# A change to a kernel

A Trainium2 kernel in raw Bass. Each change is traced through the code before it is run; then its result is given, and at the end why.

## The inputs

The reference program's inputs, by name, type and shape:

~~~text
x: float32 [4, 256, 256]
ctx_2048: float32 [4, 256, 256]
mask_BxS2_bk0: bool [4, 256]
L0_attn_Wq: float32 [256, 2048]
L0_attn_bq: float32 [2048]
L0_attn_Wk: float32 [256, 512]
L0_attn_bk: float32 [512]
L0_attn_Wv: float32 [256, 512]
L0_attn_bv: float32 [512]
L0_attn_Wo: float32 [2048, 256]
L0_attn_bo: float32 [256]
L0_ffn_c_fc: float32 [256, 1024]
L0_ffn_c_proj: float32 [256, 1024]
L1_attn_w_q: float32 [256, 256]
L1_attn_w_k: float32 [256, 256]
L1_attn_w_v: float32 [256, 256]
L1_attn_w_o: float32 [256, 256]
L1_xattn_wq: float32 [256, 256]
L1_xattn_bq: float32 [256]
L1_xattn_wkv: float32 [512, 256]
L1_xattn_bkv: float32 [512]
L1_xattn_wp: float32 [256, 256]
L1_xattn_bp: float32 [256]
L1_ffn_w1: float32 [1024, 256]
L1_ffn_b1: float32 [1024]
L1_ffn_w2: float32 [256, 1024]
L1_ffn_b2: float32 [256]
L2_attn_Wq: float32 [256, 256]
L2_attn_Wk: float32 [64, 256]
L2_attn_Wv: float32 [64, 256]
L2_attn_Wo: float32 [256, 256]
L2_ffn_router_w: float32 [8, 256]
L2_ffn_w1: float32 [8, 256, 64]
L2_ffn_w2: float32 [8, 64, 256]
L2_ffn_w3: float32 [8, 256, 64]
L3_attn_W_in: float32 [256, 1024]
L3_attn_conv_w: float32 [512, 1, 3]
L3_attn_conv_b: float32 [512]
L3_attn_W_x: float32 [512, 160]
L3_attn_W_dt: float32 [128, 512]
L3_attn_b_dt: float32 [512]
L3_attn_A_log: float32 [512, 16]
L3_attn_D: float32 [512]
L3_attn_W_out: float32 [512, 256]
L3_xattn_ln_w: float32 [256]
L3_xattn_ln_b: float32 [256]
L3_xattn_wq: float32 [2048, 256]
L3_xattn_wq_scale: float32 []
L3_xattn_q_in_scale: float32 [256]
L3_xattn_wqx: float32 [2048, 256]
L3_xattn_wqx_scale: float32 []
L3_xattn_qx_in_scale: float32 [256]
L3_xattn_wk: float32 [1024, 256]
L3_xattn_wk_scale: float32 []
L3_xattn_k_in_scale: float32 [256]
L3_xattn_wv: float32 [1024, 256]
L3_xattn_wv_scale: float32 []
L3_xattn_v_in_scale: float32 [256]
L3_xattn_w_kv_x: float32 [2048, 256]
L3_xattn_qln_w: float32 [128]
L3_xattn_qln_b: float32 [128]
L3_xattn_kln_w: float32 [128]
L3_xattn_kln_b: float32 [128]
L3_xattn_qxln_w: float32 [128]
L3_xattn_qxln_b: float32 [128]
L3_xattn_kxln_w: float32 [128]
L3_xattn_kxln_b: float32 [128]
L3_xattn_wproj: float32 [256, 4096]
L3_xattn_proj_w_scale: float32 []
L3_xattn_proj_in_scale: float32 []
L3_xattn_proj_smooth: float32 [4096]
L3_ffn_norm_w: float32 [256]
L3_ffn_router_w: float32 [32, 256]
L3_ffn_w1: float32 [32, 256, 256]
L3_ffn_w2: float32 [32, 128, 256]
L3_ffn_sg: float32 [256, 256]
L3_ffn_su: float32 [256, 256]
L3_ffn_sd: float32 [256, 256]
~~~

## The kernel

This version passes the check below. Parts that the changes do not touch are left out, as marked.

~~~python
from contextlib import ExitStack
import numpy as np
import concourse.bass as bass
from concourse import mybir
F32 = mybir.dt.float32
BF16 = mybir.dt.bfloat16
F16 = mybir.dt.float16
I32 = mybir.dt.int32
I16 = mybir.dt.int16
U8 = mybir.dt.uint8
ALU = mybir.AluOpType
ACT = mybir.ActivationFunctionType
AX = mybir.AxisListType
B, S, D, NT = 4, 256, 256, 8
# ... lines 15 to 21 left out
    at, out = 0, {}
# ... lines 23 to 31 left out
PL, PCOLS = param_layout(PARAMS)
WEIGHTS = [("Wq0", 4096), ("Wk0", 1024), ("Wv0", 1024), ("Wo0", 4096), ("cfc", 2048), ("cproj", 2048),
# ... lines 34 to 37 left out
           ("e1", 1024), ("e3", 1024), ("e2", 1024),
           ("Win", 2048), ("Wx", 896), ("Wdt", 512), ("Wout", 1024),
           ("wq3", 4096), ("wqx3", 4096), ("wk3", 2048), ("wv3", 2048), ("wkx3", 2048), ("wvx3", 2048),
           ("wproj", 8192), ("m1", 16384), ("m2", 8192), ("sg", 512), ("su", 512), ("sd", 512), ("ctxT", 2048)]
NORMS = {0: ("K", 0, True), 1: ("K", 19440, False), 2: ("W", 2048, False), 3: ("W", 4096, True), 4: ("W", 6656, False),
# ... lines 43 to 49 stand in the diff
    def __init__(self, sem, base):
        self.sem, self.base, self.count = sem, base, 0
class Signals:
    LASTING = ("w ", "even norm", "odd norm", "stage done", "params", "more params", "constants", "steps", "out")
    def __init__(self, nc, ctx):
        self.nc, self.ctx, self.made, self.idle = nc, ctx, {}, []
    def __getitem__(self, name):
        if name not in self.made:
            sem, base = self.idle.pop() if self.idle and not name.startswith("soft ") else (
                self.ctx.enter_context(self.nc.semaphore(f"s{len(self.made)}_" + name.replace(" ", "_"))), 0)
            self.made[name] = Signal(sem, base)
        return self.made[name]
    def up(self, name, n=1):
        self[name].count += n
        return self[name].sem, n
# ... lines 65 to 68 left out
class Engine:
    def __init__(self, e, own):
        self.e, self.own, self.n, self.passed = e, own.sem, 0, {}
    def wait_ge(self, signal, value):
        sem, base = (self.own, 0) if signal is self.own else (signal.sem, signal.base)
        if value > 0 and base + value > self.passed.get(sem.name, 0):
            self.passed[sem.name] = base + value
            self.e.wait_ge(sem, base + value)
    def step(self, made):
        self.n += 1
        return self.n
class Area:
    def __init__(self, mem, at, end):
        self.mem, self.at, self.end = mem, at, end
    def new(self, *shape, dt=F32):
        n = int(np.prod(shape))
        n = n if dt in (F32, I32) else (n + 1) // 2
        a = self.mem[:, self.at:self.at + n]
        self.at += n
        assert self.at <= self.end, (self.at, self.end)
        if dt != F32:
            a = a.bitcast(dt)
        if len(shape) == 2:
            a = a.rearrange("p (a b) -> p a b", b=shape[1])
        if len(shape) == 3:
            a = a.rearrange("p (a b c) -> p a b c", b=shape[1], c=shape[2])
        return a
    def ring(self, n, *shape, dt=F32):
        return [self.new(*shape, dt=dt) for _ in range(n)]
class Base:
    def __init__(self, mem, dram, out, sig):
        self.X, self.C, self.Cb, self.Z, self.W, self.K = mem[0:6]
        self.PS, self.dram, self.out, self.sig = mem[6], dram, out, sig
# ... lines 102 to 104 left out
        self.wat = {}
        at = 0
        for name in ("Wk0", "Wv0", "Wq0", "Wo0", "cfc", "cproj", "wq1", "wk1", "wv1", "wo1",
                     "wq1x", "wk1x", "wv1x", "wp1x", "w11", "w21"):
            at = self.place(name, at)
        self.place("ctxT", 0)
        at = 0
# ... lines 112 to 120 stand in the diff
    def x(self, t):
        return self.X[:, t * 256:(t + 1) * 256]
    def p(self, name):
        at, n = PL[name]
        return self.C[:, at:at + n]
    def w(self, name):
        at, n = self.wat[name]
        return self.W[:, at:at + n]
    def wk(self, name, k):
# ... lines 130 to 135 stand in the diff
    def normr(self):
        return self.W[:, 10240:10496]
    def expert(self, x):
        at = x * 768
        return self.W[:, at:at + 768]
    def load_expert(self, d, x):
        s, name = self.expert(x), f"w expert {x}"
        d.e.dma_start(s[:, 0:512], self.dram["m1"][:, x * 512:(x + 1) * 512]).then_inc(*self.sig.up(name, 16))
        d.e.dma_start(s[:, 512:768], self.dram["m2"][:, x * 256:(x + 1) * 256]).then_inc(*self.sig.up(name, 16))
    def expert_loaded(self, eng, x):
        eng.wait_ge(self.sig[f"w expert {x}"], 32)
class Norm:
    def __init__(self, g, n):
        self.g, self.sig = g, g.sig
        area, at, self.turned = NORMS[n]
        mem, zat = g.W if area == "W" else g.K, 48 + 72 * (n % 2)
        self.name = "even norm" if n % 2 == 0 else "odd norm"
        self.base = 8 * sum(1 for m in NORMS if m < n and m % 2 == n % 2)
        self.tbase = 8 * sum(1 for m in NORMS if m < n and m % 2 == n % 2 and NORMS[m][2])
        self.xn = mem[:, at:at + (512 if self.turned else 2048)].rearrange("p (t d) -> p t d", d=256)
        self.xnT = mem[:, at + 512:at + 2560].rearrange("p (k n) -> p k n", k=2) if self.turned else None
        self.st, self.mv, self.rs = (g.Z[:, zat + a:zat + a + m].rearrange("p (t c) -> p t c", t=8)
                                     for a, m in ((0, 48), (48, 16), (64, 8)))
# ... lines 159 to 200 left out
def chain_int8_rows(v, dst, src, am, sc, rc, signal):
    e = v.e
    v.step(e.tensor_reduce(am, src, AX.X, ALU.max, apply_absolute_value=True).then_inc(v.own, 1))
# ... lines 204 to 210 left out
    e.tensor_scalar(dst, dst, RND, sc, ALU.subtract, ALU.mult).then_inc(*signal)
class WeightWork:
    TERNARY = (("cfc", 1e-5), ("cproj", 1e-5), ("w11", 1e-8), ("w21", 1e-8))
    def __init__(self, g, a):
        self.g, self.sig = g, g.sig
        self.lanes = a.new(4104)
        self.tmp, self.dst = a.new(2048, dt=BF16), a.new(2048, dt=BF16)
        self.f_tmp, self.f_sum, self.f_am, self.f_rc = a.new(512), a.new(512), a.new(16), a.new(16)
        self.small = a.new(12)
        g.tern = {}
        for i, (name, _) in enumerate(self.TERNARY):
            g.tern[name] = (g.w(name)[:, 0:1024].bitcast(BF16), g.Z[:, 2 + 4 * i + 1:2 + 4 * i + 2])
    def z(self, i):
        return (self.g.Z[:, 2 + 4 * i + c:3 + 4 * i + c] for c in range(3))
    def sp(self, d):
        L, sig = self.lanes, self.sig
        for n in range(4):
            d.wait_ge(sig["lane sum"], n)
            d.e.dma_start(L[0:16, 1:4097], self.g.dram["lanes"][:, n * 4096:(n + 1) * 4096]).then_inc(*sig.up("lanes in", 16))
# ... lines 230 to 235 stand in the diff
        L, sig, C = self.lanes, self.sig, self.g.C
        for _ in range(6):
# ... lines 238 to 244 left out
        for _ in range(2 + 4 * 3):
# ... lines 246 to 259 left out
        sig = self.sig
        for _ in range(8 + 2 + 4 * 3):
# ... lines 262 to 272 left out
    def dve(self, v):
        g, sig, L, e = self.g, self.sig, self.lanes, v.e
# ... lines 275 to 317 left out
            e.scalar_tensor_tensor(self.dst, w, half, self.tmp, ALU.is_gt, ALU.subtract).then_inc(*sig.up("ternary"))
# ... lines 319 to 329 left out
        cv = L[:, 0:2048].rearrange("p (g n) -> p g n", n=128)
# ... lines 331 to 333 left out
        e.tensor_reduce(rc, cv, AX.X, ALU.max, apply_absolute_value=True).then_inc(*sig.up("ctx part"))
# ... lines 335 to 343 left out
        for _ in range(4):
            yield
        v.wait_ge(sig["ctx scaled"], 1)
# ... lines 347 to 349 left out
    def pool(self, p):
        sig, L, e = self.sig, self.lanes, p.e
        for _ in range(8):
            yield
        for i in range(4):
            part, tot, half = self.z(i)
            if i:
                yield
                p.wait_ge(sig["ternary part"], i)
                e.partition_all_reduce(tot, part, 128, bass.bass_isa.ReduceOp.add).then_inc(*sig.up("ternary sum"))
# ... lines 360 to 362 left out
        for _ in range(8):
            yield
        cv, sv = (L[:, c:c + 2048].rearrange("p (g n) -> p g n", n=128) for c in (0, 2048))
        yield
        yield
        p.wait_ge(sig["ctx part"], 1)
        e.partition_all_reduce(self.f_am, self.f_rc, 128, bass.bass_isa.ReduceOp.max).then_inc(*sig.up("ctx max"))
        yield
# ... lines 371 to 376 stand in the diff
        self.g, self.sig, self.ps = g, g.sig, g.ps
        keep = Area(g.K, 21500, WKCOLS)
        g.ctxq, g.swc = keep.new(2048, dt=BF16), keep.new(16)
# ... lines 380 to 389 stand in the diff
        xnT, base = g.norms[0].xnT, g.norms[0].tbase
        work = self.work.pe(t, ps[7])
        for s in range(-self.LEAD, self.N + 30):
            if 0 <= s < self.N:
                G, i, bk = s // 4, s % 4, ps[s % 2]
                Q, K = self.Q[G % 3], self.Kt[G % 3]
# ... lines 396 to 398 left out
                e.matmul(bk[:, 256:512], Q[:, i, 128:256], K, start=True, stop=True).then_inc(*sig.up("l0 scores"))
            if 0 <= s + self.LEAD < self.N and (s + self.LEAD) % 4 != 3:
                G, j = divmod(s + self.LEAD, 4)
                b, kv = divmod(G, 4)
                xT = [xnT[:, k, b * 256:(b + 1) * 256] for k in range(2)]
                t.wait_ge(sig["even norm xnT"], base + 2 * b + 2)
                if j == 0:
# ... lines 406 to 414 left out
                    m.then_inc(*sig.up("l0 unit"))
# ... lines 416 to 433 left out
            if 0 <= s - 4 < self.N:
                n = s - 4
                V, T = self.V[n // 4 % 4], self.T[n % 3]
# ... lines 437 to 458 left out
        g, sig, ps, e = self.g, self.sig, self.ps, v.e
        bq, bk, bv = g.p("bq0"), g.p("bk0"), g.p("bv0")
        sc = float(1.0 / np.sqrt(np.float32(128.0)))
        nx, work = g.norms[1], self.work.dve(v)
# ... lines 463 to 513 left out
    def act(self, a):
        g, sig, ps, e = self.g, self.sig, self.ps, a.e
        work = self.work.act(a)
        for s in range(-self.LEAD, self.N + 30):
# ... lines 518 to 524 left out
            if 0 <= s - 2 < self.N:
                n = s - 2
# ... lines 527 to 532 stand in the diff
        g, sig, e = self.g, self.sig, p.e
        nx, work = g.norms[1], self.work.pool(p)
        for s in range(-self.LEAD, self.N + 30):
# ... lines 536 to 542 left out
            if 0 <= s < self.N:
                P, st = self.P[s % 4], self.st[s % 5]
                p.wait_ge(sig["l0 inverse"], s + 1)
# ... lines 546 to 551 stand in the diff
    PHASES = 14
    def __init__(self, g):
        self.g, self.sig, self.ps = g, g.sig, g.ps
        a = Area(g.K, 0, 19440)
        self.ax, self.rx, self.sx, self.mul = a.new(16), a.new(16), a.new(16), a.new(NT, 4)
        self.v, self.t, self.s = a.ring(3, 256), a.ring(3, 256), a.ring(3, 256)
        self.q, self.qT = a.ring(3, 256, dt=BF16), a.ring(3, 2, 128, dt=BF16)
        self.xT, self.r32 = a.ring(3, 3, 2, 128, dt=BF16), a.ring(2, 256)
        self.rr, self.rq, self.rqT = a.ring(4, 1024), a.ring(3, 1024, dt=BF16), a.ring(3, 8, 128, dt=BF16)
        self.xm = a.new(NT, 4)
        self.wv = g.ctxq.rearrange("p (k b n) -> p k b n", k=2, b=B)
        (c1, self.s1), (c2, self.s2) = g.tern["cfc"], g.tern["cproj"]
        self.c1, self.c2 = c1.rearrange("p (k n) -> p k n", k=2), c2.rearrange("p (k n) -> p k n", k=8)
    def steps(self):
        for step in range(NT + self.PHASES - 1):
            for t in range(max(0, step - self.PHASES + 1), min(NT, step + 1)):
                yield t, step - t
    def sp(self, d):
        self.g.load(d, "ctxT")
    def pe(self, t):
        g, sig, ps, e = self.g, self.sig, self.ps, t.e
        for i, ph in self.steps():
# ... lines 574 to 591 left out
            elif ph == 5:
                T = self.xT[i % 3]
# ... lines 594 to 616 left out
    def dve(self, v):
        g, sig, ps, e = self.g, self.sig, self.ps, v.e
# ... lines 619 to 630 left out
        for i, ph in self.steps():
            x = g.x(i)
            if ph == 0:
                V, T, U, Q = self.v[i % 3], self.t[i % 3], self.s[i % 3], self.q[i % 3]
# ... lines 635 to 691 left out
        g, sig, ps, e = self.g, self.sig, self.ps, a.e
        for i, ph in self.steps():
# ... lines 694 to 717 left out
        g, sig, e = self.g, self.sig, p.e
# ... lines 719 to 726 left out
        for i, ph in self.steps():
# ... lines 728 to 735 left out
class SmallHeads:
    LEAD = 3
    def __init__(self, g, a, spare):
        self.g, self.sig, self.ps = g, g.sig, g.ps
        self.per = self.PER // 4
        self.N = B * self.per
# ... lines 742 to 745 left out
        self.quads, self.rows, self.rowsT, self.inv = a.ring(6, 256), a.ring(3, 256), a.ring(2, 2, 128), a.ring(2, 16)
        self.M, self.rest = a.ring(2, 2, 4, 2), a.ring(2, 16)
# ... lines 748 to 752 left out
        at = []
# ... lines 754 to 762 left out
        self.plan, self.number, self.made_rest, rest = {}, {}, {}, 0
        for u, (q, kind, n, c) in enumerate(sorted(at, key=lambda x: x[0])):
# ... lines 765 to 770 left out
        for u, (q, kind, b, c) in enumerate(units):
# ... lines 772 to 784 left out
    def up(self, name):
        return self.sig.up("heads " + name)
# ... lines 787 to 949 left out
    def part(self, u, kind, b, c, n):
        to = self.LEVELS[kind][n][0]
        if to == "hi":
            return self.hi[u % 3]
        if to == "mid":
            return self.hi[3]
        return (self.Q if kind == "q" else self.K)[b % self.SETS][to][:, c:c + 2, :].rearrange("p a n -> p (a n)")
    def copy_parts(self, eng, q, who):
        for u, kind, b, c, n in self.units.get(q, ()):
# ... lines 959 to 994 left out
        v.wait_ge(self.s("rest"), self.made_rest.get(("flip", tile - 3, 0), 0))
# ... lines 996 to 1046 left out
        e, M, rest, Mq = p.e, self.M[n % 2], self.rest[n % 2], self.Mq[n % 2]
# ... lines 1048 to 1065 left out
                    e.tensor_copy(to, left).then_inc(*self.up("parts"))
# ... lines 1067 to 1073 left out
    def parts(self, b, c, r, probabilities):
        Q, K = self.Q[b % self.SETS], self.K[b % self.SETS]
# ... lines 1076 to 1080 left out
class L1Attn(SmallHeads):
# ... lines 1082 to 1084 left out
    LEVELS = {"q": [("hi", "act", "low"), (0, "dve", "low"), (1, "act", None)],
              "k": [(0, "act", "high"), (1, "dve", "all"), (2, "act", None)], "v": [("v", "act", None)]}
    SCALE = 0.25
    def __init__(self, g):
        a = Area(g.K, 0, WKCOLS)
        super().__init__(g, a, a)
        self.Q = [[a.new(4, 256, dt=BF16) for _ in range(2)] for _ in range(self.SETS)]
        self.K = [[a.new(4, 256, dt=BF16) for _ in range(3)] for _ in range(self.SETS)]
        self.R = a.ring(2, 256, dt=BF16)
    def sp(self, d):
        pass
# ... lines 1096 to 1105 left out
class L1Cross(SmallHeads):
# ... lines 1107 to 1109 left out
    LEVELS = {"q": [("hi", "act", "low"), (0, "dve", "low"), (1, "act", None)],
              "k": [(0, "act", "high"), (1, "dve", "all"), (2, "act", None)], "v": [("v", "dve", None)]}
    SCALE = 0.25
    def __init__(self, g):
        a, spare = Area(g.K, 0, WKCOLS), Area(g.W, 10752, 14336)
        self.wqv = spare.new(2, 512)
        super().__init__(g, a, spare)
        self.quantised = spare.ring(2, 256)
        self.xqT = a.new(2, 1024)
        self.am, self.ax = a.new(NT, 3), a.new(3, NT)
        self.Q = [[a.new(4, 256, dt=BF16) for _ in range(2)] for _ in range(self.SETS)]
        self.staged = a.ring(3, 256)
        self.K = [[a.new(4, 256, dt=BF16) for _ in range(3)] for _ in range(self.SETS)]
        self.R = a.ring(2, 256, dt=BF16)
    def sp(self, d):
        pass
# ... lines 1126 to 1152 left out
    def act(self, a):
        g = self.g
        for r in range(2):
            m = a.e.activation(self.wqv.rearrange("p k (h r d) -> p (k h) r d", r=2, d=16)[:, :, r, :],
                               g.w("wq1x").rearrange("p (k h d) -> p (k h) d", k=2, d=16), ACT.Copy)
        m.then_inc(*self.up("prepared"))
        for i in range(NT):
            a.wait_ge(self.s("x turned"), i + 1)
            a.e.activation(self.xqT[:, :, i * 128:(i + 1) * 128], self.ps[i % 2][:, 0:256].rearrange("p (k n) -> p k n", k=2),
                           ACT.Copy).then_inc(*self.up("x kept"))
        super().act(a)
    def pool(self, p):
        for i in range(NT):
            p.wait_ge(self.g.sig[self.g.norms[4].name + " xn"], self.g.norms[4].base + NT)
            p.e.tensor_tensor(self.g.x(i), self.g.x(i), self.g.p("bp1"), ALU.add).then_inc(*self.up("biased"))
        super().pool(p)
# ... lines 1169 to 1173 left out
        v.wait_ge(self.s("rest"), self.made_rest.get(("flip", tile - 2, 0), 0))
# ... lines 1175 to 1203 left out
class L1Ffn:
    PHASES = 14
    def __init__(self, g):
        self.g, self.sig, self.ps = g, g.sig, g.ps
        a = Area(g.K, 0, 20020)
        self.st, self.sc = a.new(NT, 2, 16), a.new(NT, 2, 4)
        self.r1, self.rq, self.rqT = a.ring(2, 256), a.ring(3, 256, dt=BF16), a.ring(3, 2, 128, dt=BF16)
        self.rh, self.rt = a.ring(4, 1024), a.ring(3, 1024)
        self.rg, self.rgT = a.ring(3, 1024, dt=BF16), a.ring(3, 8, 128, dt=BF16)
        (w1, self.s1), (w2, self.s2) = g.tern["w11"], g.tern["w21"]
        self.w1, self.w2 = w1.rearrange("p (k n) -> p k n", k=2), w2.rearrange("p (k n) -> p k n", k=8)
    def steps(self):
        for step in range(NT + self.PHASES - 1):
            for t in range(max(0, step - self.PHASES + 1), min(NT, step + 1)):
                yield t, step - t
    def sp(self, d):
        for name in ("wq2", "wk2", "wv2", "wo2"):
            self.g.load(d, name)
    def pe(self, t):
        g, sig, ps, e = self.g, self.sig, self.ps, t.e
        t.wait_ge(sig["w ternary"], 64)
        for i, ph in self.steps():
# ... lines 1226 to 1255 left out
    def dve(self, v):
        g, sig, ps, e = self.g, self.sig, self.ps, v.e
        xn = g.norms[5].xn
        for i, ph in self.steps():
            s0, s1, c0, c1 = self.st[:, i, 0, :], self.st[:, i, 1, :], self.sc[:, i, 0, :], self.sc[:, i, 1, :]
            H, T = self.rh[i % 4], self.rt[i % 3]
# ... lines 1262 to 1316 left out
        g, sig, ps, e = self.g, self.sig, self.ps, a.e
        for i, ph in self.steps():
# ... lines 1319 to 1338 left out
        g, sig, e = self.g, self.sig, p.e
        for i, ph in self.steps():
# ... lines 1341 to 1355 left out
class L2Attn(SmallHeads):
# ... lines 1357 to 1359 left out
    LEVELS = {"q": [("hi", "act", "odd"), (0, "dve", "odd"), (1, "act", None)],
              "k": [("hi", "act", "half"), (0, "dve", "first"), ("mid", "act", "first"), ("last", "act", None)],
              "v": [("v", "act", None)]}
    SCALE = float(1.0 / np.sqrt(np.float32(8.0)))
    def __init__(self, g):
        a = Area(g.K, 0, 17460)
        super().__init__(g, a, a)
# ... lines 1367 to 1374 stand in the diff
        g.loaded(t, "wq2")
        if kind != "v":
            return self.project(t, g.wk("wq2" if kind == "q" else "wk2", 2), xnT, c, b, bank)
        for k in range(2):
            m = e.matmul(bank[:, 0:64], xnT[:, k, (2 * b + c) * 128:(2 * b + c + 1) * 128], g.wk("wv2", 2)[:, k, :],
# ... lines 1380 to 1392 left out
    def parts(self, b, c, r, probabilities):
        Q, K = self.Q[b % 2], self.K[b % 2]
        second = K[2] if probabilities else K[1]
# ... lines 1396 to 1410 left out
    def __init__(self, g):
        self.g, self.sig, self.ps = g, g.sig, g.ps
        a = Area(g.K, 0, 17460)
        self.ctx, self.cT = a.new(8, 256), a.new(2, 1024)
        self.bytes = a.new(256).bitcast(U8)
        self.m, self.mm, self.va = a.new(4, 256), a.new(4, 256), a.new(4)
        self.S, self.P, self.T, self.st = a.ring(3, 256), a.ring(3, 256), a.ring(3, 2, 128), a.new(NT, 4)
    def steps(self):
        for step in range(NT + self.PHASES - 1):
            for t in range(max(0, step - self.PHASES + 1), min(NT, step + 1)):
                yield t, step - t
    def sp(self, d):
        g, sig = self.g, self.sig
        d.e.dma_start(self.ctx.rearrange("p a b -> p (a b)"), g.dram["ctx"]).then_inc(*sig.up("l2c ctx", 16))
        d.e.dma_start(self.cT.rearrange("p a b -> p (a b)"), g.dram["ctxT"]).then_inc(*sig.up("l2c ctxT", 16))
        d.e.dma_start(self.bytes, g.dram["mask"].partition_broadcast(128)).then_inc(*sig.up("l2c mask", 16))
    def pe(self, t):
        g, sig, ps, e = self.g, self.sig, self.ps, t.e
        xnT = g.norms[7].xnT
        for i, ph in self.steps():
# ... lines 1431 to 1454 left out
        g, sig, ps, e = self.g, self.sig, self.ps, v.e
# ... lines 1456 to 1460 left out
        for i, ph in self.steps():
# ... lines 1462 to 1488 left out
        g, sig, ps, e = self.g, self.sig, self.ps, a.e
        for i, ph in self.steps():
# ... lines 1491 to 1503 left out
    def pool(self, p):
        for i, ph in self.steps():
            if ph == 6:
                self.g.norms[8].rstd(p, i)
class L2Moe:
    PAIRS = ((0, 2), (1, 3), (4, 6), (5, 7))
    def __init__(self, g):
        self.g, self.sig, self.ps = g, g.sig, g.ps
        a = Area(g.K, 2560, 20020)
        self.xb = a.new(2, 1024, dt=BF16)
        self.wb = [a.new(1024, dt=BF16) for _ in range(3)]
        self.ext, self.rep, self.m8, self.sel = a.new(NT, 14), a.new(NT, 14), a.new(NT, 8), a.new(NT, 8)
        self.ex, self.total = a.new(NT, 8), a.new(2, NT)
        self.gate, self.hT = a.new(NT, 8), a.new(4, 1024, dt=BF16)
        self.r1, self.re, self.r3 = (a.ring(8, 512, dt=BF16) for _ in range(3))
        self.ro, self.rf = a.ring(6, 512, dt=BF16), a.ring(4, 512)
# ... lines 1520 to 1527 left out
    def sp(self, d):
        pass
    def pe(self, t):
        g, sig, ps, e = self.g, self.sig, self.ps, t.e
# ... lines 1532 to 1563 left out
        g, sig, ps, e = self.g, self.sig, self.ps, v.e
# ... lines 1565 to 1603 left out
        sig, e, ext = self.sig, v.e, self.ext
# ... lines 1605 to 1614 left out
        sig, e, ext, rep = self.sig, v.e, self.ext, self.rep
# ... lines 1616 to 1635 left out
        g, sig, ps, e = self.g, self.sig, self.ps, a.e
# ... lines 1637 to 1671 left out
    def pool(self, p):
        p.e.memset(self.ext[:, :, 8:14], PAD).then_inc(*self.sig.up("l2m padded"))
        p.e.memset(self.sel[:, :, 2:8], PAD).then_inc(*self.sig.up("l2m padded"))
        for i, tile, pair in (z for n in range(28) for z in self.routed(n - 2)):
            if pair == 3:
                self.g.norms[9].rstd(p, tile)
class L3Attn:
    FIRST, N, LAST = -17, 128, 141
    FRONT, GATES, BACK = ((0, -17), (1, 9)), ((0, 32), (1, 84)), ((0, 71), (1, 133))
    def __init__(self, g):
        self.g, self.sig, self.ps = g, g.sig, g.ps
# ... lines 1683 to 1711 left out
    def sp(self, d):
        pass
    def pe(self, t):
        g, sig, ps, e = self.g, self.sig, self.ps, t.e
        Win, Wx, Wdt, Wout = g.wk("Win", 2), g.wk("Wx", 4), g.w("Wdt"), g.wk("Wout", 4)
# ... lines 1717 to 1803 left out
        g, sig, ps, e = self.g, self.sig, self.ps, v.e
# ... lines 1805 to 1853 left out
        sig, e, bc, r = self.sig, v.e, self.bc[h], self.tmp[4]
# ... lines 1855 to 1873 left out
        sig, e = self.sig, v.e
# ... lines 1875 to 1895 left out
    def act(self, a):
        g, sig, ps, e = self.g, self.sig, self.ps, a.e
# ... lines 1898 to 1902 left out
        for n in range(self.FIRST, self.LAST):
# ... lines 1904 to 1965 left out
            if n - 1 in self.spread_at:
# ... lines 1967 to 1977 left out
                e.activation(self.Crow[s % 4], ps[2][:, :], ACT.Copy).then_inc(*sig.up("m spread"))
            if 0 <= n < self.N:
# ... lines 1980 to 1984 left out
                e.activation(self.a[n % 3].rearrange("p (b n) -> p b n", b=2)[:, :, 1:256],
                             self.dt[h][:, i, :].rearrange("p (b n) -> p b n", b=2)[:, :, 1:256], ACT.Exp,
                             scale=Av[:, i, s:s + 1]).then_inc(*sig.up("m a"))
    def pool(self, p):
        sig, e = self.sig, p.e
        for xp in self.xp:
            for c in (0, 257):
                e.memset(xp[:, :, c:c + 1], 0.0).then_inc(*sig.up("m edges"))
        for a in self.a:
            for c in (0, 256):
                e.memset(a[:, c:c + 1], 0.0).then_inc(*sig.up("m edges"))
class L3Cross:
    FIRST, LEAD, N = -26, 5, 128
    PREP, FFN = (-26, 0, 32, 64), (94, 101, 108)
    ORDER = (2, 0, 3, 1)
# ... lines 2000 to 2012 stand in the diff
        self.rst, self.tok = a.ring(4, 40), a.ring(3, 512)
        self.fT = g.K[:, 2640:4688].rearrange("p (k n) -> p k n", k=2)
        order = []
        for s in range(self.FIRST, self.N + 7):
            order += [("prep", b, ph // 5) for b, ph in self.at(self.PREP, s, 10) if ph % 5 == 3]
            order += [("ffn", b, ph - 5) for b, ph in self.at(self.FFN, s, 7) if ph >= 5]
# ... lines 2019 to 2021 left out
    def at(self, starts, s, length):
        for b, start in enumerate(starts):
            if 0 <= s - start < length:
                yield b, s - start
    def unit(self, s):
        if 0 <= s < self.N:
# ... lines 2028 to 2044 stand in the diff
    def pe(self, t):
        g, sig, ps, e = self.g, self.sig, self.ps, t.e
        wproj = g.wk("wproj", 32)
        for s in range(self.FIRST, self.N + 7):
            for b, ph in self.at(self.PREP, s, 10):
                if ph % 5 == 3:
                    i = 2 * b + ph // 5
                    t.wait_ge(sig["x kept"], self.number["prep", b, ph // 5])
                    t.wait_ge(sig["x normed"], i + 1)
# ... lines 2054 to 2056 left out
            for b, ph in self.at(self.FFN, s, 7):
                if ph >= 5:
                    t.wait_ge(sig["x kept"], self.number["ffn", b, ph - 5])
                    t.wait_ge(sig["f normed"], 2 * b + ph - 4)
# ... lines 2061 to 2063 left out
            if 0 <= s < self.N:
                G, i = divmod(s, 4)
                Q, K, bk = self.Q[G % 3], self.K[G % 3], ps[s % 2]
# ... lines 2067 to 2110 left out
    def project(self, t, u, G, j):
        g, sig, e, bk = self.g, self.sig, t.e, self.ps[2 + u % 2]
        b, cross, c = G // 8, G // 4 % 2, G % 4
        xs, cx = self.xs[b % 2], self.ctx[b % 2]
# ... lines 2115 to 2118 left out
            t.wait_ge(sig["x rows"], 3 * G0 + j0 + 1)
        if j in (1, 2):
# ... lines 2121 to 2141 stand in the diff
        sc6, hw = g.p("scal"), g.p("hw")
        isq = float(1.0 / np.sqrt(np.float32(128.0)))
        e.reciprocal(self.rins, g.p("ins")).then_inc(*sig.up("x factors"))
# ... lines 2145 to 2203 left out
        sig, e = self.sig, v.e
# ... lines 2205 to 2218 left out
    def prep_norm(self, v, t, part):
        sig, e, g, u = self.sig, v.e, self.g, NT + t
        X, Y, st, mv, rs = self.X[t % 2], self.Y[t % 2], self.st2, self.mv2, self.rs2
# ... lines 2222 to 2226 left out
        elif part == 1:
            v.wait_ge(sig["n rstd"], 2 * t + 1)
            v.step(e.tensor_scalar(X, g.x(t), mv[:, t, 0:1], rs[:, t:t + 1], ALU.subtract, ALU.mult).then_inc(v.own, 1))
# ... lines 2230 to 2233 left out
        elif part == 2:
# ... lines 2235 to 2237 left out
            e.tensor_scalar(Y, X, mv[:, u, 0:1], rs[:, u:u + 1], ALU.subtract, ALU.mult).then_inc(*sig.up("x normed"))
    def prep_round(self, v, n, i, part):
# ... lines 2240 to 2246 stand in the diff
            v.step(m.then_inc(v.own, 1))
        elif part == 1:
# ... lines 2249 to 2251 left out
            v.step(e.tensor_scalar(p.bitcast(I16), y.bitcast(I16), 0x7F80, None, ALU.bitwise_and).then_inc(v.own, 1))
            v.wait_ge(v.own, v.n)
# ... lines 2254 to 2261 stand in the diff
        if part == 0:
            v.wait_ge(sig["x final"], t + 1)
# ... lines 2264 to 2266 left out
        elif part == 1:
            v.wait_ge(sig["f rstd"], t + 1)
            v.wait_ge(sig["f residual"], t - 1)
            e.tensor_scalar(A, g.x(t), mv[:, t, 0:1], rs[:, t:t + 1], ALU.subtract, ALU.mult).then_inc(*sig.up("f rows"))
        elif part == 3:
            v.wait_ge(sig["f rms"], t + 1)
            v.wait_ge(sig["x normr"], 16)
            e.scalar_tensor_tensor(Y, A, rs[:, NT + t:NT + t + 1], g.normr, ALU.mult, ALU.mult).then_inc(*sig.up("f normed"))
    def act(self, a):
        g, sig, ps, e = self.g, self.sig, self.ps, a.e
        sc6, hw = g.p("scal"), g.p("hw")
        a.wait_ge(sig["x factors"], 6)
        for s in range(self.FIRST, self.N + 7):
            for b, ph in self.at(self.PREP, s, 30):
                if ph in (3, 8):
# ... lines 2282 to 2288 stand in the diff
                    a.step(m.then_inc(a.own, 1))
# ... lines 2290 to 2303 stand in the diff
                        a.wait_ge(sig["f rows"], i + 1)
                        a.wait_ge(sig["w f stored"], 32 * b)
                        a.wait_ge(sig["x turned"], self.number["ffn", b - 1, i % 2] + 1 if b else self.number["prep", 3, 1] + 1)
                        e.activation(self.Y[i % 2], self.X[i % 2], ACT.Square,
                                     accum_out=self.st2[:, NT + i, 0:1]).then_inc(*sig.up("f squares"))
                elif ph >= 5:
                    i, u = 2 * b + ph - 5, self.number["ffn", b, ph - 5]
                    a.wait_ge(sig["x turned"], u + 1)
                    a.wait_ge(sig["x kept"], u)
                    a.wait_ge(sig["x unit"], 96)
                    e.activation(self.fT[:, :, i * 128:(i + 1) * 128], ps[5][:, 0:256].rearrange("p (k n) -> p k n", k=2),
                                 ACT.Copy).then_inc(*sig.up("x kept"))
            if 0 <= s < self.N:
                P, st = self.P[s % 3], self.st[s % 4]
# ... lines 2318 to 2322 left out
            for u, G, j in self.unit(s + self.LEAD):
                if j == 3:
                    a.wait_ge(sig["x unit"], u + 1)
                    a.wait_ge(sig["x values"], 4 * G - 8)
                    e.activation(self.V[G % 3], ps[2 + u % 2][:, :].rearrange("p (a n) -> p a n", a=2), ACT.Copy,
                                 scale=1.0 if G // 4 % 2 else sc6[:, 3:4]).then_inc(*sig.up("x v"))
            if 0 <= s - 1 < self.N:
# ... lines 2330 to 2332 left out
                e.activation(self.T[n % 2], ps[4][:, :], ACT.Copy).then_inc(*sig.up("x T"))
            if 0 <= s - 2 < self.N:
# ... lines 2335 to 2338 left out
                e.activation(self.y8[n // 2 % 2][:, n % 2 * 256:n % 2 * 256 + 256], ps[6][:, 0:256], ACT.Copy,
                             scale=self.rsm[:, c:c + 1]).then_inc(*sig.up("x smoothed"))
            for u, G, j in self.unit(s + self.LEAD - 2):
                if j < 3:
                    cross, n = G // 4 % 2, self.number["rows", G, j]
# ... lines 2344 to 2355 left out
        g, sig, e = self.g, self.sig, p.e
# ... lines 2357 to 2401 left out
        sig, e, g, u = self.sig, p.e, self.g, NT + t
# ... lines 2403 to 2420 left out
        self.g, self.sig, self.ps = g, g.sig, g.ps
        a = Area(g.K, 4688, WKCOLS)
        self.X, self.Y = a.ring(2, 256), a.ring(2, 256)
        self.st2, self.mv2, self.rs2 = a.new(2 * NT, 6), a.new(2 * NT, 2), a.new(2 * NT)
        self.fT = g.K[:, 2640:4688].rearrange("p (k n) -> p k n", k=2)
        self.consts, self.normr = a.new(ROUTE), a.new(256)
# ... lines 2427 to 2430 left out
        self.place, self.placed, self.p8 = a.new(NT, 32), a.new(NT, 32), a.new(NT, 8)
        self.slot, self.slots2, self.where = a.new(NT, 4, dt=I32), a.new(2, 32, dt=I32), a.new(2, 32, dt=F16)
        self.index, self.first, self.expert, self.gate, self.total = (a.new(64, dt=I32), a.new(64, dt=I32), a.new(2), a.new(NT, 4),
                                                                      a.new(2, NT))
# ... lines 2435 to 2852 left out
class Start:
    FIRST = ("Wk0", "Wv0", "Wq0", "Wo0", "cfc", "cproj", "wq1", "wk1", "wv1", "wo1", "wq1x", "wk1x", "wv1x", "wp1x",
             "w11", "w21")
    def __init__(self, g):
        self.g, self.sig = g, g.sig
    def sp(self, d):
        g, sig = self.g, self.sig
        xv = g.dram["x"].rearrange("(t p) d -> t p d", p=128)
        for t in range(NT):
            d.e.dma_start(g.x(t), xv[t]).then_inc(*sig.up(f"x{t} in", 16))
        n = PL["bq1"][0]
        d.e.dma_start(g.C[:, 0:n], g.dram["params"][:, 0:n]).then_inc(*sig.up("params", 16))
        for name in self.FIRST:
            g.load(d, name)
            if name == "cfc":
                d.e.dma_start(g.C[:, n:PCOLS], g.dram["params"][:, n:PCOLS]).then_inc(*sig.up("more params", 16))
# ... lines 2869 to 2881 left out
    def pool(self, p):
        p.wait_ge(self.sig["constants"], 4)
        for t in range(NT):
            self.g.norms[0].rstd(p, t)
    def pe(self, t):
        t.wait_ge(self.sig["constants"], 4)
        t.wait_ge(self.sig["params"], 16)
        for i in range(NT):
            self.g.norms[0].turn(t, i, self.g.ps[7])
    def act(self, a):
        a.wait_ge(self.sig["constants"], 4)
        a.wait_ge(self.sig["params"], 16)
        for i in range(NT):
            self.g.norms[0].keep(a, i, self.g.ps[7])
def program(nc, dram, out, first=0, last=12):
    with ExitStack() as ctx:
        mem = [ctx.enter_context(nc.sbuf_tensor(n, [128, c], dt)) for n, c, dt in
               (("X", 2048, F32), ("C", PCOLS, F32), ("Cb", 256, BF16), ("Z", 200, F32), ("W", WCOLS, F32), ("K", WKCOLS, F32))]
        mem.append(ctx.enter_context(nc.psum_tensor("ps", [128, 4096], F32)))
        sig = Signals(nc, ctx)
# ... lines 2902 to 2907 stand in the diff
        engines = {}
        for n, stage in enumerate(stages):
            done = 4 * n
            @block.sync
            def _(e):
                d = engines.setdefault("sp", Engine(e, sig["steps sp"]))
# ... lines 2914 to 2916 left out
            def _(e):
# ... lines 2918 to 2922 left out
            def _(e):
# ... lines 2924 to 2928 left out
            def _(e):
# ... lines 2930 to 2934 left out
            def _(e):
# ... lines 2936 to 2958 left out
~~~

## The check

Each version is built for the chip and then run in the instruction-level simulator with its race detector on. The run must end, and the outputs must be finite and agree with the reference within bounds. A version can fail by a data race, a semaphore race, a deadlock, NaN or inf, wrong values, a read of memory that it has not written, or a refusal by the build. The simulator fills memory that was never written with NaN and refuses most reads of bytes that still belong to an earlier tile. The race detector takes semaphore waits and drains, with what follows from them, as order. Queue order serves between TensorE's matmuls and transposes, except in the row-tile case below; on another engine it does not order a compute instruction's write after an earlier compute instruction's read, whatever the distance. It also counts as data races, when nothing orders them, two engines on one PSUM bank and 32-partition quadrant, reads included; two matmuls from different row tiles of one tiling mode into one bank and quadrant; and two Pool instructions in which different Q7 cores both read or both write the same 16 partitions, the cores being counted from each operand's start partition. A wait on an engine's compute instruction covers its earlier compute instructions. Most reads of SBUF or PSUM bytes last written under another tensor's name are refused, padding included.

## Change 1, to the kernel above

~~~diff
--- before.py
+++ after.py
@@ -43,7 +43,7 @@
          5: ("W", 8704, False), 6: ("K", 20020, True), 7: ("K", 17460, True), 8: ("K", 20020, True), 9: ("K", 0, True)}
 TOGETHER = [("cfc",), ("cproj",), ("w11",), ("w21",), ("Wk0",), ("Wv0",), ("Wq0",), ("Wo0",), ("wq1", "wk1", "wv1", "wo1"),
             ("wq1x",), ("wp1x",), ("wk1x", "wv1x"), ("ctxT",), ("wq2", "wk2", "wv2", "wo2"), ("e1", "e3", "e2"),
-            ("Win", "Wx", "Wdt", "Wout"), ("wq3", "wqx3", "wk3", "wv3", "wvx3"), ("wkx3", "wproj")]
+            ("Win", "Wx", "Wdt", "Wout"), ("wkx3", "wvx3"), ("wproj",)]
 GROUP = {name: names[0] for names in TOGETHER for name in names}
 GROUPS = {names[0]: len(names) for names in TOGETHER}
 class Signal:
@@ -112,9 +112,11 @@
         for name in ("wq2", "wk2", "wv2", "wo2"):
             at = self.place(name, at)
         at = 3200
-        for name in ("e1", "e3", "e2", "Win", "Wx", "Wdt", "Wout", "wq3", "wqx3", "wk3", "wv3", "wvx3"):
+        for name in ("e1", "e3", "e2", "Win", "Wx", "Wdt", "Wout", "wkx3", "wvx3"):
             at = self.place(name, at)
-        self.place("wkx3", self.place("wproj", 0))
+        self.place("wproj", 0)
+        self.kv_parts = self.W[:, at:at + 6144].rearrange("p (b n) -> p b n", n=768)
+        self.q_parts = [self.W[:, at + 6144 + 1536 * i:at + 7680 + 1536 * i].rearrange("p (b n) -> p b n", n=768) for i in range(2)]
     def place(self, name, at):
         self.wat[name] = (at, dict(WEIGHTS)[name])
         return at + self.wat[name][1]
@@ -130,6 +132,9 @@
         return self.w(name).rearrange("p (k n) -> p k n", k=k)
     def load(self, d, name):
         d.e.dma_start(self.w(name), self.dram[name]).then_inc(*self.sig.up("w " + GROUP[name], 16))
+    def parts_stored(self, d):
+        for i in range(3):
+            d.wait_ge(self.sig[f"w split stored {i}"], 128)
     def loaded(self, eng, name):
         eng.wait_ge(self.sig["w " + GROUP[name]], 16 * GROUPS[GROUP[name]])
     @property
@@ -230,6 +235,8 @@
         for i, (name, _) in enumerate(self.TERNARY):
             d.wait_ge(sig["ternary"], i + 1)
             d.e.dma_start(self.g.tern[name][0], self.dst).then_inc(*sig.up("w ternary", 16))
+        for _ in range(31):
+            yield
         d.wait_ge(sig["int8 turned"], 4)
         d.e.dma_start(L[:, 0:2048], self.g.dram["ctxT"]).then_inc(*sig.up("ctx in", 16))
     def pe(self, t, bank):
@@ -371,6 +378,53 @@
         yield
         p.wait_ge(sig["ctx scale"], 1)
         e.tensor_tensor(sv, cv, self.f_rc.unsqueeze(2).to_broadcast([128, 16, 128]), ALU.mult).then_inc(*sig.up("ctx scaled"))
+class SplitWeights:
+    FIRST, N = 27, 24
+    def __init__(self, g):
+        self.g, self.sig = g, g.sig
+        cfc, w11, w21 = (g.wat[name][0] + 1024 for name in ("cfc", "w11", "w21"))
+        at = ((cfc, w21), (cfc + 512, w21 + 768), (w21 + 1536, w11))
+        self.w = [g.W[:, i:i + 512] for i, _ in at]
+        self.out = [g.W[:, o:o + 768] for _, o in at]
+        self.blocks = [(("wq3", "wqx3")[x], k * 2048 + c * 512, 2 * x + k) for x in range(2) for c in range(4) for k in range(2)]
+        self.blocks += [(("wk3", "wv3")[x], k * 1024 + c * 512, 4 + 2 * x + k) for x in range(2) for k in range(2) for c in range(2)]
+    def part(self, n, i):
+        return self.out[n % 3].bitcast(BF16)[:, i * 512:(i + 1) * 512]
+    def at(self, n):
+        if 0 <= n - self.FIRST < self.N:
+            yield n - self.FIRST
+    def sp(self, d, s):
+        g, sig = self.g, self.sig
+        for n in self.at(s + 1):
+            name, c, _ = self.blocks[n]
+            d.wait_ge(sig["ternary"], 4)
+            d.wait_ge(sig["split third"], n - 2)
+            d.e.dma_start(self.w[n % 3], g.dram[name][:, c:c + 512]).then_inc(*sig.up(f"split in {n % 3}", 16))
+        for n in self.at(s - 1):
+            d.wait_ge(sig["split third"], n + 1)
+            d.e.dma_start(g.parts[n], self.out[n % 3]).then_inc(*sig.up(f"w split stored {n % 3}", 16))
+    def act(self, a, s):
+        g, sig, e = self.g, self.sig, a.e
+        for n in self.at(s):
+            w, i = self.w[n % 3], self.blocks[n][2]
+            scale = g.p("ins")[:, i:i + 1]
+            a.wait_ge(sig["more params"], 16)
+            a.wait_ge(sig[f"split in {n % 3}"], 16 * (n // 3) + 16)
+            a.wait_ge(sig[f"w split stored {n % 3}"], 16 * (n // 3))
+            a.step(e.activation(self.part(n, 0), w, ACT.Copy, scale=scale).then_inc(a.own, 1))
+            a.wait_ge(a.own, a.n)
+            e.activation(w, w, ACT.Copy, scale=scale).then_inc(*sig.up("split first"))
+        for n in self.at(s - 1):
+            a.wait_ge(sig["split rest"], n + 1)
+            e.activation(self.part(n, 1), self.w[n % 3], ACT.Copy).then_inc(*sig.up("split second"))
+    def pool(self, p, s):
+        sig, e = self.sig, p.e
+        for n in self.at(s - 1):
+            p.wait_ge(sig["split second"], n + 1)
+            e.tensor_tensor(self.part(n, 2), self.w[n % 3], self.part(n, 1), ALU.subtract).then_inc(*sig.up("split third"))
+        for n in self.at(s):
+            p.wait_ge(sig["split first"], n + 1)
+            e.tensor_tensor(self.w[n % 3], self.w[n % 3], self.part(n, 0), ALU.subtract).then_inc(*sig.up("split rest"))
 class L0Attn:
     LEAD, N = 5, 64
     def __init__(self, g):
@@ -380,10 +434,15 @@
         a = Area(g.K, 2560, 19440)
         self.work = WeightWork(g, a)
         self.work.bank = g.ps[7]
+        self.split = SplitWeights(g)
         self.P, self.T, self.st = a.ring(4, 512), a.ring(3, 512), a.ring(5, 8)
         self.Q, self.Kt, self.V, self.O = a.ring(3, 4, 256), a.ring(3, 256), a.ring(4, 256), a.ring(4, 256)
     def sp(self, d):
-        self.work.sp(d)
+        work = self.work.sp(d)
+        for s in range(-self.LEAD, self.N + 30):
+            self.split.sp(d, s)
+            if s >= 3:
+                next(work, None)
     def pe(self, t):
         g, sig, ps, e = self.g, self.sig, self.ps, t.e
         Wq, Wk, Wv, Wo = g.wk("Wq0", 2), g.wk("Wk0", 2), g.wk("Wv0", 2), g.wk("Wo0", 16)
@@ -527,6 +586,7 @@
                 a.wait_ge(sig["l0 turned"], n + 1)
                 a.wait_ge(sig["l0 values"], n - 2)
                 e.activation(self.T[n % 3], ps[2 + n % 2][:, :], ACT.Copy).then_inc(*sig.up("l0 T"))
+            self.split.act(a, s)
             if s >= 3:
                 next(work, None)
     def pool(self, p):
@@ -546,6 +606,7 @@
                 Pv = P[:, 0:512].rearrange("p (a k) -> p a k", a=2)
                 e.tensor_tensor(Pv, Pv, st[:, 4:6].unsqueeze(2).to_broadcast([128, 2, 256]),
                                 ALU.mult).then_inc(*sig.up("l0 scaled"))
+            self.split.pool(p, s)
             if s >= 3:
                 next(work, None)
 class L0Cross:
@@ -1367,8 +1428,10 @@
         self.Q = [[a.new(8, 256, dt=BF16) for _ in range(2)] for _ in range(self.SETS)]
         self.K = [[a.new(2, 256, dt=BF16) for _ in range(3)] for _ in range(self.SETS)]
     def sp(self, d):
-        for name in ("e1", "e3", "e2", "Win", "Wx", "Wdt", "Wout", "wq3", "wqx3", "wk3", "wv3", "wvx3"):
+        for name in ("e1", "e3", "e2", "Win", "Wx", "Wdt", "Wout", "wkx3", "wvx3"):
             self.g.load(d, name)
+        self.g.parts_stored(d)
+        d.e.dma_start(self.g.kv_parts, self.g.parts[16:24].rearrange("b p n -> p b n")).then_inc(*self.sig.up("w kv parts", 16))
     def unit(self, t, kind, b, c, bank):
         g, e = self.g, t.e
         xnT = g.norms[6].xnT
@@ -2000,13 +2063,13 @@
     def __init__(self, g):
         self.g, self.sig, self.ps = g, g.sig, g.ps
         a, c = Area(g.K, 2640, WKCOLS), Area(g.C, PL["bq0"][0], PL["convw"][0])
-        xs = a.new(4, 2, 256)
+        xs = a.new(4, 2, 256, dt=BF16)
         small = a.new(64)
         self.rins, self.rsm, self.wsq, self.pw, self.hws = (small[:, i:j] for i, j in ((0, 8), (8, 40), (40, 44), (44, 45), (45, 49)))
         self.X, self.Y, self.ln, self.ctx = a.ring(2, 256), a.ring(2, 256), a.new(2, 256), a.ring(2, 2, 256)
         self.st2, self.mv2, self.rs2 = a.new(2 * NT, 6), a.new(2 * NT, 2), a.new(2 * NT)
-        self.qy, self.qp, self.qo, self.qs = a.new(512, dt=BF16), a.new(512, dt=BF16), a.new(512, dt=BF16), a.new(512)
-        self.xs = [xs, a.new(4, 2, 256)]
+        self.qy, self.qp, self.qs = a.new(512, dt=BF16), a.new(512, dt=BF16), a.new(512)
+        self.xs = [xs, a.new(4, 2, 256, dt=BF16)]
         self.y8, self.p8, self.s32, self.o8 = a.ring(2, 512, dt=BF16), a.ring(2, 512, dt=BF16), c.ring(2, 512), c.ring(3, 512)
         self.Q, self.K, self.V = a.ring(3, 4, 256), a.ring(3, 2, 256), a.ring(3, 2, 256)
         self.P, self.T, self.st = a.ring(3, 512), a.ring(2, 512), a.ring(4, 8)
@@ -2028,17 +2091,25 @@
             yield (s, *divmod(s, 4))
     def sp(self, d):
         g, sig = self.g, self.sig
-        g.load(d, "wproj")
-        g.load(d, "wkx3")
-        d.e.dma_start(g.normr, g.dram["normr"]).then_inc(*sig.up("x normr", 16))
         cv = g.dram["ctxT"].rearrange("p (k n) -> p k n", k=2)
-        for b in range(B):
-            d.wait_ge(sig["x unit"], 32 * (b - 1))
-            d.e.dma_start(self.ctx[b % 2], cv[:, :, b * 256:(b + 1) * 256]).then_inc(*sig.up("x ctx", 16))
-            d.wait_ge(sig["x ctx"], 16 * b + 16)
-        for i in range(6):
-            d.wait_ge(sig["f normed"], i + 1)
-            d.e.dma_start(g.rows[i * 128:(i + 1) * 128, :], self.Y[i % 2]).then_inc(*sig.up("w f stored", 16))
+        for s in range(self.FIRST, self.N + 7):
+            for G in range(self.N // 4):
+                if s == max(4 * G - 10, self.FIRST):
+                    d.wait_ge(sig["x unit"], 4 * G - 5)
+                    d.e.dma_start(g.q_parts[G % 2], g.parts[G % 8 * 2:G % 8 * 2 + 2].rearrange("b p n -> p b n")).then_inc(
+                        *sig.up(f"x q parts {G % 2}", 16))
+            for b in range(B):
+                if s == max(32 * b - 36, self.FIRST):
+                    d.wait_ge(sig["x unit"], 32 * (b - 1))
+                    d.e.dma_start(self.ctx[b % 2], cv[:, :, b * 256:(b + 1) * 256]).then_inc(*sig.up(f"x ctx {b % 2}", 16))
+            if s == self.FIRST:
+                g.load(d, "wproj")
+                d.e.dma_start(g.normr, g.dram["normr"]).then_inc(*sig.up("x normr", 16))
+            for b, ph in self.at(self.FFN, s, 5):
+                if ph == 4:
+                    for i in (2 * b, 2 * b + 1):
+                        d.wait_ge(sig["f normed"], i + 1)
+                        d.e.dma_start(g.rows[i * 128:(i + 1) * 128, :], self.Y[i % 2]).then_inc(*sig.up("w f stored", 16))
         d.wait_ge(sig["x unit"], self.N)
         for e in range(14, 32):
             g.load_expert(d, e)
@@ -2121,21 +2192,30 @@
             t.wait_ge(sig["xs"], 4 * b + (4 if cross else 2))
         elif not cross:
             t.wait_ge(sig["xs"], 4 * b + (1 if j == 0 else 3))
-        t.wait_ge(sig["x ctx"], 16 * b + 16)
-        g.loaded(t, "wkx3")
-        g.loaded(t, "wq3")
         if j in (1, 2):
-            W = g.wk("wqx3" if cross else "wq3", 2)
+            t.wait_ge(sig[f"x q parts {G % 2}"], 16 * (G // 2) + 16)
             for k in range(2):
-                m = e.matmul(bk[:, :], xs[:, cross, k, (j - 1) * 128:j * 128], W[:, k, c * 512:(c + 1) * 512], start=k == 0,
-                             stop=k == 1)
-        else:
-            W = g.wk(("wkx3" if cross else "wk3") if j == 0 else ("wvx3" if cross else "wv3"), 2)
-            lhs = cx if cross else xs[:, 2 + j // 3, :, :]
+                W = g.q_parts[G % 2][:, k, :].bitcast(BF16)
+                for p in range(3):
+                    m = e.matmul(bk[:, :], xs[:, cross, k, (j - 1) * 128:j * 128], W[:, p * 512:(p + 1) * 512], start=k == 0 and p == 0,
+                                 stop=k == 1 and p == 2)
+        elif cross:
+            t.wait_ge(sig[f"x ctx {b % 2}"], 16 * (b // 2) + 16)
+            g.loaded(t, "wkx3")
+            W = g.wk("wkx3" if j == 0 else "wvx3", 2)
             for a in range(2):
                 for k in range(2):
-                    m = e.matmul(bk[:, a * 256:(a + 1) * 256], lhs[:, k, a * 128:(a + 1) * 128], W[:, k, c * 256:(c + 1) * 256],
+                    m = e.matmul(bk[:, a * 256:(a + 1) * 256], cx[:, k, a * 128:(a + 1) * 128], W[:, k, c * 256:(c + 1) * 256],
                                  start=k == 0, stop=k == 1)
+        else:
+            t.wait_ge(sig["w kv parts"], 16)
+            for a in range(2):
+                for k in range(2):
+                    W = g.kv_parts[:, j // 3 * 4 + 2 * k + c // 2, :].bitcast(BF16)
+                    for p in range(3):
+                        at = p * 512 + c % 2 * 256
+                        m = e.matmul(bk[:, a * 256:(a + 1) * 256], xs[:, 2 + j // 3, k, a * 128:(a + 1) * 128], W[:, at:at + 256],
+                                     start=k == 0 and p == 0, stop=k == 1 and p == 2)
         m.then_inc(*sig.up("x unit"))
     def dve(self, v):
         g, sig, ps, e = self.g, self.sig, self.ps, v.e
@@ -2240,7 +2320,7 @@
         sig, e, y, p = self.sig, v.e, self.qy, self.qp
         if part == 0:
             v.wait_ge(sig["x ln"], 2 * (n // 4) + 2)
-            v.wait_ge(sig["n rounded"], n)
+            v.wait_ge(sig["xs"], n)
             for k in range(2):
                 m = e.tensor_scalar(y[:, k * 256:(k + 1) * 256], self.ln[:, k, :], self.rins[:, 2 * i + k:2 * i + k + 1], 448.0,
                                     ALU.mult, ALU.min)
@@ -2254,8 +2334,9 @@
             e.tensor_scalar(p, p, 2.0 ** -6, 1.5 * 2.0 ** 20, ALU.max, ALU.mult).then_inc(*sig.up("n half"))
         elif part == 3:
             v.wait_ge(sig["n sum"], n + 1)
-            v.wait_ge(sig["xs"], n)
-            e.tensor_tensor(self.qo, self.qs, p, ALU.subtract).then_inc(*sig.up("n rounded"))
+            v.wait_ge(sig["x unit"], 32 * (n // 4 - 1))
+            e.tensor_tensor(self.xs[n // 4 % 2][:, i, :, :].rearrange("p k n -> p (k n)"), self.qs, p,
+                            ALU.subtract).then_inc(*sig.up("xs"))
     def ffn_norm(self, v, t, part):
         sig, e, g = self.sig, v.e, self.g
         A, Y, st, mv, rs = self.X[t % 2], self.Y[t % 2], self.st2, self.mv2, self.rs2
@@ -2282,7 +2363,7 @@
                     i, u = ph // 5, self.number["prep", b, ph // 5]
                     a.wait_ge(sig["x turned"], u + 1)
                     a.wait_ge(sig["x kept"], u)
-                    a.wait_ge(sig["n rounded"], 4 * b)
+                    a.wait_ge(sig["xs"], 4 * b)
                     for k in range(2):
                         m = e.activation(self.ln[:, k, i * 128:(i + 1) * 128], ps[5][:, k * 128:(k + 1) * 128], ACT.Identity,
                                          scale=g.p("lnw")[:, k:k + 1], bias=g.p("lnb")[:, k:k + 1])
@@ -2290,14 +2371,6 @@
                     a.wait_ge(a.own, a.n)
                     e.nop().then_inc(*sig.up("x kept"))
                     e.nop().then_inc(*sig.up("x ln"))
-                elif ph >= 10 and ph % 5 == 4:
-                    n, i = 4 * b + (ph - 10) // 5, self.ORDER[(ph - 10) // 5]
-                    a.wait_ge(sig["n rounded"], n + 1)
-                    a.wait_ge(sig["x unit"], 32 * (b - 1))
-                    for k in range(2):
-                        m = e.activation(self.xs[b % 2][:, i, k, :], self.qo[:, k * 256:(k + 1) * 256], ACT.Copy,
-                                         scale=g.p("ins")[:, 2 * i + k:2 * i + k + 1])
-                    m.then_inc(*sig.up("xs"))
             for b, ph in self.at(self.FFN, s, 7):
                 if ph == 2:
                     for i in (2 * b, 2 * b + 1):
@@ -2902,6 +2975,7 @@
         g = Base(mem, dram, out, sig)
         g.rows = nc.dram_tensor("token_rows", (1024, 256), F32, kind="Internal").ap()
         g.results = nc.dram_tensor("results", (128 * L3Moe.TILES, 256), F32, kind="Internal").ap()
+        g.parts = nc.dram_tensor("split_weights", (24, 128, 768), F32, kind="Internal").ap()
         g.norms = {n: Norm(g, n) for n in NORMS}
         stages = [Start(g), *(make(g) for end, make in STAGES if end <= last)]
         block = ctx.enter_context(nc.Block())
~~~

### Trace

1. Diff, in order.
   - `TOGETHER` drops wq3, wqx3, wk3, wv3. It makes ("wkx3","wvx3") and ("wproj",) the groups.
   - W layout: wkx3 and wvx3 follow Wout, then `kv_parts` (6144 columns) and two `q_parts` (1536 each). wproj stays at 0.
   - `parts_stored` waits on three "w split stored" semaphores.
   - `WeightWork.sp` becomes a generator with 31 yields before its "ctx in" DMA.
   - New `SplitWeights` uses SP, ACT and Pool, three slots in W, and DRAM `parts`.
   - L0Attn calls it on the three engines.
   - L2Attn loads kv_parts.
   - L3Cross: `xs` becomes BF16, `qo` goes, and SP gets a stepped schedule with "x q parts" and "x ctx 0/1".
   - `project` multiplies by three bf16 parts. DVE writes xs directly, "n rounded" becomes "xs", and the ACT scaling block goes.
   - DRAM tensor `split_weights` is added.

2. W addresses. From 3200: e1, e3, e2 end at 6272, Win 8320, Wx 9216, Wdt 9728, Wout 10752, wkx3 12800, wvx3 14848. kv_parts ends at 20992 and q_parts at 22528 and 24064. The old layout reached 25088, so the space exists.

3. Split slots. Their w regions start at cfc+1024, cfc+1536 and w21+2560. Their out regions start at w21+1024, w21+1792 and w11+1024. The ternary copies use only columns 0:1024 of each matrix, and SP waits `sig["ternary"], 4` before the first load. The third w slot runs past w21, the last matrix placed, so it meets none of the weights loaded there. No overlap is visible.

4. Split handshakes, n=0, 3, 23. Load n waits "split third" n-2, so at n=3 it needs count 1, the end of block 0 in slot 0. ACT waits "split in" 16*(n//3)+16 (16, 32, 128) and "w split stored" 16*(n//3) (0, 16, 112). Each slot has 8 blocks, hence the 128 in `parts_stored`. ACT waits on itself between writing part 0 and rescaling w. Pool "rest" waits "split first", ACT "second" waits "rest", and Pool "third" waits "second". Every Pool operand is SBUF. The chain closes.

5. Could the yields cause a deadlock? `next(work)` begins at s=3, so "ctx in" is issued at s=34, after SP has waited "split third" 7 for the store of n=6. DVE must not need "ctx in" before Pool can reach step 34. The DVE and PE yields that decide it are left out, so this remains an unconfirmed risk.

6. Block indices. The q blocks run x, c, k, giving 8x+2c+k. The reader takes G%8*2+k, with G%8 = 4*cross+c. The k/v reader takes 4*(j//3)+2k+c//2 beyond 16, and the list is 16+4x+2k+c. The scale columns 2x+k and 4+2x+k match the removed scaling of xs[i] by 2i+k. The rounded values have few significant bits and fit bf16, so the arithmetic holds.

7. SP in L3Cross. q_parts for G waits x unit 4G-5. Unit j=2 of group G-2 is number 4G-6, which gives count 4G-5. ctx b=2 waits 32, after the last unit of batch 0. The f stores come at s=98, 105, 112. At 98, q_parts for G=27 has already been issued, and G=28 is first needed by PE near s=108, so that wait holds nothing up. PE formerly waited for wproj inside the wkx3 group. Whether another wait covers wproj now is in left-out lines.

8. xs handshake. DVE waits x unit 32*(b-1) before writing xs[b%2], which covers batch b-2. Each n gives one "xs", as before. ACT's wait "xs" 4b covers the reads of ln, because xs follows them on DVE.

9. Does shrinking xs move anything that has a fixed partner? The area begins `Area(g.K, 2640, WKCOLS)`. Formerly xs[0] took 4*2*256 = 2048 fp32 columns, 2640..4688. The unchanged line `self.fT = g.K[:, 2640:4688]` lies exactly over it, and ACT waits `sig["x unit"], 96` before writing fT, which frees xs[0] (batch 2). Now `n = (n+1)//2` gives 1024 columns, so xs[0] is 2640..3664. Then come `small` at 3664..3728, X[0] 3728..3984, X[1] 3984..4240, Y[0] 4240..4496 and Y[1] 4496..4752.

10. fT viewed as k=2 has its k=1 half at 3664..4688. ACT's first ffn copy, i=0 at s=99, writes 2640..2768 and 3664..3792. The second range covers all of `small` (rins, rsm, wsq, pw, hws) and the first 64 columns of X[0]. i=1 writes 3792..3920, i=2 3920..4048, and i=4 4176..4304, reaching X[1] and Y[0]. These lie in live buffers.

11. Are those accesses ordered? `rsm` is the scale of ACT's "x smoothed" at n=s-2, up to s=129, so the very copies after s=99 read overwritten scales. The Trainium skill's VectorE page reports the hazard for same-engine scalars, ScalarE's `scale` operand included, when no semaphore stands between. X[0] is also rewritten by DVE: `e.tensor_scalar(A, g.x(t), ...)` for t=2, batch 1, start 101, waits on "f rstd" and "f residual" 1. Neither printed name is raised by ACT's fT copy. The copy's waits ("x turned", "x kept", "x unit" 96) likewise name no later X access. The "x unit" wait protected xs only. Nothing printed orders fT against small, X and Y.

12. Weighing. The split pipeline closes. The wproj wait and the yield alignment cannot be settled. The fT overlap is certain from printed addresses and would also spoil the scales in `small` and fT itself. The race detector should meet it before any output comparison, so the forecast is a data race on K columns 3664..4688, with wrong values as the alternative.

Verdict before the run: it fails with a data race (chance of passing: 4 in 100).

### Result

The version failed with a data race.

~~~text
RaceCondition: Single-core race (core 0)
WRITE(K) without proper synchronization with prior op READ(K) which is Pool instruction #1135, but this WRITE is only synchronized with Pool instructions through #1134.
Prior Instruction I-26374 :  PL TensorScalarPtr wait:S[s91_x_moments]>=78 out=[dt.float32@K_set+18312:[[22580, 128], [1, 4]]] in=[dt.float32@K_set+18305:[[22580, 128], [2, 4]], dt.float32@K_set+3704:[[22580, 128], [1, 1]], 0.00001] op0=AluOpType.mult reverse0=False op1=AluOpType.add reverse1=False apply_transpose=False is_tensor_scalar_addr=False is_scalar_tensor_tensor=False is_tensor_tensor_scan=False negate_second_output=False  update:S[s33_steps_pool]++1
Current Instruction I-25201 : ACT Activation wait:S[s7_x5_in]>=105 out=[dt.float32@K_set+2640:[[22580, 128], [1024, 2], [1, 128]]] in=[dt.float32@ps_set+2560:[[4096, 128], [1, 256]], 0, 1, 0] func=ActivationFunctionType.Copy  update:S[s7_x5_in]++1
~~~

## Trying a fix

Steps 9 and 10 found it: ACT's first `fT` copy (2640, step 1024) also writes 3664..3792, while Pool reads 3704, which is `wsq[0]`. The repair must keep live buffers off `fT`'s 2048 columns; waiting for them instead would stall units still needing them.

~~~diff
--- before.py
+++ after.py
@@ -2065,4 +2065,5 @@
         a, c = Area(g.K, 2640, WKCOLS), Area(g.C, PL["bq0"][0], PL["convw"][0])
         xs = a.new(4, 2, 256, dt=BF16)
+        a.at = 4688
         small = a.new(64)
         self.rins, self.rsm, self.wsq, self.pw, self.hws = (small[:, i:j] for i, j in ((0, 8), (8, 40), (40, 44), (44, 45), (45, 49)))
~~~

`small`, X and Y return to their addresses before the change, and `fT` again meets only `xs[0]`, which the wait for 96 units frees. The area ends 1280 columns below the old end: 1024 from `xs[1]`, 256 from `qo`. It must therefore fit. The run got as far as the ffn copies, so the split pipeline and the wproj load are likely sound. What remains is a later fault this race hid, in the stores or the expert loads. Chance of passing: 84 in 100.

The patched version passed the check.

The run confirms that moving `small` and the buffers behind it past `fT` cures the fault; the patched version was not run on a chip. It adds no wait and undoes no line of the change. It gives up 1024 of the columns that the BF16 `xs` freed: 3664..4688 now serve only `fT`. `a.at = 4688` is one more fixed number to keep in step with the slice `g.K[:, 2640:4688]`.

## Why change 1 failed

The deciding rule is address arithmetic in the code: a fixed slice of K does not follow the area that shares its columns. Before the change the fp32 `xs[0]` filled the window exactly, so the wait for "x unit" 96 protected all of it. A chip would be harmed too (not run): the copy at s=99 overwrites `rsm`, which ACT's "x smoothed" still uses as scale up to s=129, whatever the timing.

The trace in hindsight. The trace's forecast was right, and steps 9 and 10 decided it. Step 11 followed `rsm` and X[0]; the message names Pool's read in the same block. The last sentence of step 11 is too broad: the copy waits for "x turned", which PE likely raises in left-out lines after its `t.wait_ge(sig["f normed"], 2 * b + ph - 4)`, so DVE's accesses to X up to that "f normed" are ordered before the copy. What the message shows to lack order is Pool's read of `small`, and no wait could save `rsm`, which is still needed afterwards. Step 3 rested on the unprinted size of w21, step 5 on left-out DVE and PE yields, and step 7 on left-out lines for the wproj wait. The patched version keeps the split pipeline, the 31 yields and the loads unchanged, so the result settles those doubts for the check: none of them fails it.

To carry over. When a buffer in a bump-allocated area changes dtype or size, recompute the start of every later buffer and compare it with each hard-coded slice of the same tensor, here `g.K[:, 2640:4688]`, including what its waits were written to protect.
